# A change to a kernel

A Trainium2 kernel in raw Bass. Each change is traced through the code before it is run; then its result is given, and at the end why.

## The inputs

From the reference program:

~~~python
kernel_name = 'mk_metaformer_d1_conv_nhwc512_r4_15d77f'
_drawn_inputs = setup_inputs
def setup_inputs(seed: int=0):
    np.random.seed(seed)
    _w = jnp.asarray
    def _rec_inputs():
        import jax
        import jax.numpy as jnp
        _gk = jax.random.key(seed)
        x = -0.000125 + 0.9999 * jax.random.normal(jax.random.fold_in(_gk, 1), (16, 16, 16, 128), jnp.float32)
        return x
    x = _rec_inputs()
    def _L0_conv_setup():
        import jax, jax.numpy as jnp
        import numpy as np
        GROUPS = 8
        STRIDES = (1, 1)
        DILATION = (1, 1)
        key = jax.random.key(seed)
        k1, k2, k3 = jax.random.split(key, 3)
        inputs = jax.random.normal(k1, (16, 16, 16, 128), dtype=jnp.float32)
        kernel = jax.random.normal(k2, (3, 3, 128 // GROUPS, 128), dtype=jnp.float32) * 0.05
        bias = jax.random.normal(k3, (128,), dtype=jnp.float32) * 0.05
        return {'inputs': inputs, 'kernel': kernel, 'bias': bias}
    _L0_conv_all = _L0_conv_setup()
    _L0_conv_in = {k: v for k, v in _L0_conv_all.items() if k in ('kernel', 'bias')}
    del _L0_conv_all
    def _L0_ffn_setup():
        import jax, jax.numpy as jnp
        import numpy as np
        B, S, D, H, E, K = (2, 512, 128, 256, 8, 2)
        def _moe(x, router_w, w_gate, w_up, w_down):
            bsz, seq, d = x.shape
            flat = x.reshape(-1, d)
            logits = flat @ router_w.T
            topk_vals, topk_idx = jax.lax.top_k(logits, K)
            topk_w = jax.nn.softmax(topk_vals, axis=-1)
            s = flat.shape[0]
            dense_w = jnp.zeros((s, E), dtype=flat.dtype).at[jnp.arange(s)[:, None], topk_idx].add(topk_w)
            g = jnp.einsum('sd,edh->esh', flat, w_gate)
            u = jnp.einsum('sd,edh->esh', flat, w_up)
            y = jnp.einsum('esh,ehd->esd', jax.nn.silu(g) * u, w_down)
            out = jnp.einsum('esd,se->sd', y, dense_w)
            return out.reshape(bsz, seq, d)
        key = jax.random.key(seed)
        k1, k2, k3, k4, k5 = jax.random.split(key, 5)
        return {'x': jax.random.normal(k1, (B, S, D), dtype=jnp.float32), 'router_w': jax.random.normal(k2, (E, D), dtype=jnp.float32) * D ** (-0.5), 'w_gate': jax.random.normal(k3, (E, D, H), dtype=jnp.float32) * D ** (-0.5), 'w_up': jax.random.normal(k4, (E, D, H), dtype=jnp.float32) * D ** (-0.5), 'w_down': jax.random.normal(k5, (E, H, D), dtype=jnp.float32) * H ** (-0.5)}
    _L0_ffn_all = _L0_ffn_setup()
    _L0_ffn_in = {k: v for k, v in _L0_ffn_all.items() if k in ('router_w', 'w_gate', 'w_up', 'w_down')}
    del _L0_ffn_all
    return {'x': x, 'L0_conv_kernel': _L0_conv_in['kernel'], 'L0_conv_bias': _L0_conv_in['bias'], 'L0_ffn_router_w': _L0_ffn_in['router_w'], 'L0_ffn_w_gate': _L0_ffn_in['w_gate'], 'L0_ffn_w_up': _L0_ffn_in['w_up'], 'L0_ffn_w_down': _L0_ffn_in['w_down']}
def setup_inputs(seed=0):
    import zlib
    import numpy as np
    out = dict(_drawn_inputs(seed))
    spreads = {}
    factors = {}
    for name, (base, spread) in spreads.items():
        noise = np.random.default_rng([zlib.crc32(name.encode()), seed]).standard_normal(out[name].shape)
        drawn = base * np.exp(spread * noise) if base else spread * noise
        out[name] = jnp.asarray(drawn.astype(out[name].dtype))
    for name, factor in factors.items():
        out[name] = (out[name] * factor).astype(out[name].dtype)
    return out
~~~

## The kernel

This version passes the check below. Parts that the changes do not touch are left out, as marked.

~~~python
from contextlib import ExitStack
import numpy as np
import concourse.bass as bass
from concourse import mybir
ALU = mybir.AluOpType
ACT = mybir.ActivationFunctionType
AX = mybir.AxisListType
F32 = mybir.dt.float32
F32R = mybir.dt.float32r
BF16 = mybir.dt.bfloat16
U32 = mybir.dt.uint32
I32 = mybir.dt.int32
P = 128
IMG, HH, WW = 2, 16, 16
PAIRS = HH // 2
N = IMG * HH * WW
TT = N // P
CHUNKS = 8
TOK = CHUNKS * N
E = 8
H = 256
GROUPS = 8
GC = P // GROUPS
CH = 2
HC = P // CH
HG = GROUPS // CH
BANDS = 2 * 3
EPS_CONV, EPS_FFN = 1e-6, 1e-5
BT = 2 * TT
BATCHES = CHUNKS // 2
SETS = [(0, 3), (3, 4)]
NT = [(b1 - b0) * BT for b0, b1 in SETS]
GOFF = [b0 * BT * P for b0, b1 in SETS]
CAP = [nt * P + P for nt in NT]
TILES = [2 * nt + E for nt in NT]
SLOTS = [t // 2 for t in TILES]
FIRST = [sum(SLOTS[:g]) for g in range(len(SETS))]
UNITS = sum(SLOTS)
SET_OF_BATCH = [g for g, (b0, b1) in enumerate(SETS) for _ in range(b0, b1)]
SET_OF_UNIT = [g for g, s in enumerate(SLOTS) for _ in range(s)]
ROW = P + 2
WROW = 2 * 2 * H + 2 * 2 * P
RING = 8
NOWHERE = 1 << 20
PIECE = 4
def metaformer_moe(nc, x_rows, x_cols, conv_k, conv_b, router, expert_w, out):
    zs = [nc.dram_tensor(f"zs{g}", [E * CAP[g] + P, ROW], F32, kind="Internal").ap() for g in range(len(SETS))]
    yb = nc.dram_tensor("yb", [2 * TOK, P], F32, kind="Internal").ap()
    with ExitStack() as ctx:
        def sb(name, shape, dt=F32):
            return ctx.enter_context(nc.sbuf_tensor(name, shape, dt))
        def sem(name):
            return ctx.enter_context(nc.semaphore(name))
# ... lines 54 to 56 left out
        iod = sb("iod", [P, BT, E])
        ecap = sb("ecap", [P, len(SETS), E])
        tri = sb("tri", [P, E, E])
        tile_id, tile_row = sb("tile_id", [P, 1]), sb("tile_row", [P, 1])
# ... lines 61 to 73 left out
        ew = sb("ew", [P, E, 3 * H])
# ... lines 75 to 77 left out
        xc = sb("xc", [P, CHUNKS, N])
# ... lines 79 to 96 left out
        gap, gap_n, th = sb("gap", [P, BT]), sb("gap_n", [P, BT]), sb("th", [P, BT])
        base = sb("base", [P, BATCHES, E])
        place = sb("place", [P, BT, E])
        chosen = sb("chosen", [P, 2, BT, E])
# ... lines 101 to 103 left out
        tri_t, ends = sb("tri_t", [P, E, E]), sb("ends", [P, E])
        passed_by = sb("passed_by", [P, 2, E])
        entry_s = sb("entry_s", [P, 2])
        entry = sb("entry", [P, 2])
        tab = [sb(f"tab{g}", [1, 2 * TILES[g]], I32) for g in range(len(SETS))]
        base_i = [sb(f"base_i{g}", [1, E], I32) for g in range(len(SETS))]
        zt = sb("zt", [P, RING, 2, ROW])
        z_hi = [sb(f"z_hi{b}", [P, 2, P], F32R) for b in range(2)]
        z_lo = [sb(f"z_lo{b}", [P, 2, P], F32R) for b in range(2)]
        sg = [sb(f"sg{b}", [P, 2, H]) for b in range(2)]
        hh = [sb(f"hh{b}", [P, 2, H]) for b in range(2)]
        h_hi = [sb(f"h_hi{b}", [P, 2 * H], F32R) for b in range(2)]
        h_lo = [sb(f"h_lo{b}", [P, 2 * H], F32R) for b in range(2)]
        y_part = [sb(f"y_part{b}", [P, 2, P]) for b in range(2)]
        y = [sb(f"y{b}", [P, 2, P]) for b in range(3)]
        yt = ew[:].rearrange("p e c -> p (e c)")[:, 0:2 * NT[0] * P].rearrange("p (k t c) -> p k t c", k=2, c=P)
        def bank(name, cols=N):
            return ctx.enter_context(nc.psum_tensor(name, [P, cols], F32))
        ps_z0, ps_z1 = bank("ps_z0"), bank("ps_z1")
        ps_gu0, ps_gu1 = bank("ps_gu0", 2 * N), bank("ps_gu1", 2 * N)
        ps_h, ps_y = bank("ps_h"), bank("ps_y")
        ps_x = [ps_z0[:], ps_z1[:]]
        ps_conv = [ps_gu0[:, 0:N], ps_gu0[:, N:2 * N]]
        ps_t = [ps_gu1[:, 0:N], ps_gu1[:, N:2 * N]]
        ps_r = [ps_h[:], ps_y[:]]
        ps_z = [ps_z0[:], ps_z1[:]]
        ps_gu = [ps_gu0[:], ps_gu1[:]]
        x_loaded = [sem(f"x_loaded{n}") for n in range(CHUNKS)]
        xc_loaded = [sem(f"xc_loaded{n}") for n in range(CHUNKS)]
        ck_loaded, bias_loaded, rw_loaded = sem("ck_loaded"), sem("bias_loaded"), sem("rw_loaded")
        ew_loaded = [sem(f"ew_loaded{e}") for e in range(E)]
        ident_zeroed, ident_ready, own_ready = sem("ident_zeroed"), sem("ident_ready"), sem("own_ready")
        pads_zeroed, neghalf_ready, nulls_ready = sem("pads_zeroed"), sem("neghalf_ready"), sem("nulls_ready")
        masks_made, consts_ready, iod_ready = sem("masks_made"), sem("consts_ready"), sem("iod_ready")
        upper_ready = sem("upper_ready")
        ckc_hi_ready, ckc_lo_ready = sem("ckc_hi_ready"), sem("ckc_lo_ready")
# ... lines 140 to 156 left out
        table_step, entry_ready, table_ps_ready, table_ready = (
            sem("table_step"), sem("entry_ready"), sem("table_ps_ready"), sem("table_ready"))
        nulls_stored = [sem(f"nulls_stored{g}") for g in range(len(SETS))]
        zt_loaded = [sem(f"zt_loaded{r}") for r in range(RING)]
        zT_ready, z_hi_ready, z_lo_ready = sem("zT_ready"), sem("z_hi_ready"), sem("z_lo_ready")
# ... lines 162 to 170 left out
        def spread(engine, dst, src, done):
            engine.tensor_tensor(
                dst[:].rearrange("p k (a g o) -> p (k a) g o", a=2, g=HG),
                src.rearrange("p k (g o) -> p k g o", g=1).broadcast_to([P, CH * BANDS * 2, HG, GC]),
                own[:].rearrange("p (k g) o -> p k g o", k=1).broadcast_to([P, CH * BANDS * 2, HG, GC]),
                ALU.mult).then_inc(done, 1)
        def y_uses(u, buf):
            return len([v for v in range(u + 1) if v % 3 == buf])
        @block.sync
        def _(sp):
            def load_x(n):
                sp.dma_start(xt[:, n * TT:(n + 1) * TT, :], x_rows[n]).then_inc(x_loaded[n], 16)
            def load_xc(n):
                sp.dma_start(xc[:, n, :], x_cols[n]).then_inc(xc_loaded[n], 16)
            load_x(0)
            load_x(1)
            load_xc(0)
            for n in range(2, CHUNKS):
                load_x(n)
                load_xc(n - 1)
                sp.dma_start(ew[:, n - 2], expert_w[:, n - 2]).then_inc(ew_loaded[n - 2], 16)
            load_xc(CHUNKS - 1)
            for e in range(CHUNKS - 2, E):
                sp.dma_start(ew[:, e], expert_w[:, e]).then_inc(ew_loaded[e], 16)
            sp.wait_ge(nulls_ready, 2)
            for g in range(len(SETS)):
                sp.dma_start(zs[g][E * CAP[g]:E * CAP[g] + P, :], nulls[:]).then_inc(nulls_stored[g], 16)
            def pad_regions(g):
                sp.wait_ge(table_ready, 2 * g + 2)
                _, ends_at = nc.values_load_multi_w_load_instructions(
                    base_i[g][0:1, :], engines=[mybir.EngineType.SP], min_val=0, max_val=E * CAP[g],
                    skip_runtime_bounds_check_because="a region's count is at most the tokens of the set")
                for e in range(E):
                    sp.dma_start(zs[g][bass.ds(ends_at[e], P), :], nulls[:]).then_inc(nulls_stored[g], 16)
                for b in range(*SETS[g]):
                    sp.wait_ge(scattered[b], 16 * 2 * BT)
                sp.wait_ge(nulls_stored[g], 16 * (E + 1))
            def load_units(first, last):
                g = SET_OF_UNIT[first]
                i = 2 * (first - FIRST[g])
                _, rows = nc.values_load_multi_w_load_instructions(
                    tab[g][0:1, TILES[g] + i:TILES[g] + i + 2 * (last - first)], engines=[mybir.EngineType.SP],
                    min_val=0, max_val=E * CAP[g],
                    skip_runtime_bounds_check_because="the table's rows are clamped to the null tile on the chip")
                for u in range(first, last):
                    if u >= RING:
                        sp.wait_ge(y_stored[(u - RING) % 3], 32 * y_uses(u - RING, (u - RING) % 3))
                    for s in range(2):
                        sp.dma_start(zt[:, u % RING, s, :], zs[g][bass.ds(rows[2 * (u - first) + s], P), :]
                                     ).then_inc(zt_loaded[u % RING], 16)
            def load_set(g, lo, hi):
                for first in range(lo, hi, 4):
                    load_units(first, min(first + 4, hi))
            def gather_rows(g):
                last = FIRST[g] + SLOTS[g] - 1
                for buf in range(3):
                    sp.wait_ge(y_stored[buf], 32 * y_uses(last, buf))
                for b in range(len(SETS) - 1):
                    if g > b:
                        sp.wait_ge(rows_ready, NT[b] // PIECE)
                for k in range(2):
                    lo = k * TOK + GOFF[g]
                    sp.dma_start(yt[:, k, 0:NT[g], :], yb[lo:lo + P * NT[g], :].rearrange("(p t) c -> p t c", p=P)
                                 ).then_inc(yt_loaded[g], 16)
            def store_rows(g):
                before = sum(NT[:g]) // PIECE
                rows = out[GOFF[g]:GOFF[g] + P * NT[g], :].rearrange("(p t) c -> p t c", p=P)
                for i in range(NT[g] // PIECE):
                    sp.wait_ge(rows_ready, before + i + 1)
                    lo = GOFF[g] // P + i * PIECE
                    sp.dma_start(rows[:, i * PIECE:(i + 1) * PIECE, :], xt[:, lo:lo + PIECE, :]
                                 ).then_inc(out_stored, 16)
            pad_regions(0)
            load_set(0, 0, FIRST[1])
            pad_regions(1)
            load_set(1, FIRST[1], FIRST[1] + 8)
            gather_rows(0)
            load_set(1, FIRST[1] + 8, UNITS)
            store_rows(0)
            gather_rows(1)
            store_rows(1)
            sp.wait_ge(out_stored, 16 * TOK // P // PIECE)
        @block.tensor
        def _(pe):
            def keep_warm(times):
                for _ in range(times):
                    nc.tensor.matmul(ps_y[:, 0:P], ident[:], ident[:], start=True, stop=True)
            def transpose_x(n):
                pe.wait_ge(xn_ready, n + 1)
                if n >= 2:
                    pe.wait_ge(pad_lo_ready, n - 1)
                for q in range(TT):
                    last = nc.tensor.transpose(ps_x[n % 2][:, q * P:(q + 1) * P], xn[n % 2][:, q, :], ident[:])
                last.then_inc(xnT_ready, 1)
            def conv(n, h):
                if h == 0:
# ... lines 267 to 270 left out
                for step, (w, v) in enumerate([(ck_hi, pad_hi[n % 2]), (ck_lo, pad_hi[n % 2]), (ck_hi, pad_lo[n % 2])]):
                    if n == 0 and h == 0 and step == 1:
                        pe.wait_ge(ck_lo_ready, 1)
                    if h == 0 and step == 2:
                        pe.wait_ge(pad_lo_ready, n + 1)
                    for k in range(BANDS):
# ... lines 277 to 282 left out
            def rows_and_logits(n):
                b = n // 2
                pe.wait_ge(t_ready, n + 1)
                if n >= 2:
                    pe.wait_ge(t_copied, n - 1)
                for t in range(TT):
                    last = nc.tensor.transpose(ps_t[n % 2][:, t * P:(t + 1) * P], xc[:, n, t * P:(t + 1) * P], ident[:])
                last.then_inc(t_rows_ready, 1)
                if n % 2 == 0 and b >= 2:
                    pe.wait_ge(slots_ready, b - 1)
                for t in range(TT):
                    lo = (n % 2 * TT + t) * E
                    last = nc.tensor.matmul(ps_r[b % 2][:, lo:lo + E], xc[:, n, t * P:(t + 1) * P], rwc[:],
                                            start=True, stop=True)
                last.then_inc(logits_ready, 1)
            def rank(b):
                pe.wait_ge(mask_ready, b + 1)
                dst = ps_r[b % 2][:, BT * E:BT * E + (BT + 1) * E].rearrange("p (t e) -> p t e", e=E)
                nc.tensor.matmul(dst, upper[:], mask[:], start=True, stop=False)
                for t in range(BT):
                    last = nc.tensor.matmul(dst[:, t + 1:BT + 1, :], ones[:],
                                            mask[:, t:t + 1, :].broadcast_to([P, BT - t, E]),
                                            start=False, stop=t == BT - 1)
                last.then_inc(rank_ready, 1)
            def table(g, dst):
                pe.wait_ge(entry_ready, g + 1)
                for c in range(2):
                    last = nc.tensor.matmul(dst[0:1, c * TILES[g]:(c + 1) * TILES[g]], entry[0:TILES[g], c:c + 1],
                                            ident[0:TILES[g], 0:TILES[g]], start=True, stop=True)
                last.then_inc(table_ps_ready, 1)
            def experts_of(first, last):
                g = SET_OF_UNIT[first]
                i = 2 * (first - FIRST[g])
                pe.wait_ge(table_ready, 2 * g + 1)
                _, at = nc.values_load_multi_w_load_instructions(
                    tab[g][0:1, i:i + 2 * (last - first)], engines=[mybir.EngineType.PE],
                    min_val=0, max_val=(E - 1) * WROW,
                    skip_runtime_bounds_check_because="the table's experts are clamped to the last one on the chip")
                return {u: at[2 * (u - first):2 * (u - first) + 2] for u in range(first, last)}
            def transpose_z(u):
                pe.wait_ge(zt_loaded[u % RING], 32 * (u // RING + 1))
                if u >= 2:
                    pe.wait_ge(z_hi_ready, u - 1)
                    pe.wait_ge(z_lo_ready, u - 1)
                for s in range(2):
                    last = nc.tensor.transpose(ps_z[u % 2][:, s * P:(s + 1) * P], zt[:, u % RING, s, 0:P], ident[:])
                last.then_inc(zT_ready, 1)
            def gate_up(u, at):
                pe.wait_ge(z_hi_ready, u + 1)
                pe.wait_ge(z_lo_ready, u + 1)
                if u >= 2:
                    pe.wait_ge(h_ready, u - 1)
                for s in range(2):
                    hi, lo = wall[:, bass.ds(at[s], 2 * H)], wall[:, bass.ds(at[s] + 2 * H, 2 * H)]
                    dst = ps_gu[u % 2][:, s * N:(s + 1) * N]
                    nc.tensor.matmul(dst, z_lo[u % 2][:, s, :], hi, start=True, stop=False)
                    nc.tensor.matmul(dst, z_hi[u % 2][:, s, :], hi, start=False, stop=False)
                    last = nc.tensor.matmul(dst, z_hi[u % 2][:, s, :], lo, start=False, stop=True)
                last.then_inc(gu_ready, 1)
            def transpose_h(u):
                pe.wait_ge(h_ready, u + 1)
                if u >= 1:
                    pe.wait_ge(h_lo_ready, u)
                for q in range(4):
                    last = nc.tensor.transpose(ps_h[:, q * P:(q + 1) * P],
                                               hh[u % 2][:, q // 2, q % 2 * P:(q % 2 + 1) * P], ident[:])
                last.then_inc(hT_ready, 1)
# ... lines 350 to 364 left out
            pe.wait_ge(rw_step, 3)
            nc.tensor.transpose(ps_h[:, 0:E], rw_c[:], ident[0:E, 0:E]).then_inc(rwT_ready, 1)
            keep_warm(4)
            transpose_x(0)
            keep_warm(4)
            pe.wait_ge(ck_hi_ready, 1)
            for n in range(CHUNKS):
                conv(n, 0)
                if n >= 1:
                    if n == 1:
                        pe.wait_ge(rwc_ready, 1)
                    rows_and_logits(n - 1)
                if n + 1 < CHUNKS:
                    transpose_x(n + 1)
                conv(n, 1)
                if n % 2 == 0 and n >= 2:
                    pe.wait_ge(upper_ready, 2)
                    rank(n // 2 - 1)
                if n == CHUNKS - 1:
                    table(0, ps_h[:, 2 * N // 4:N])
            rows_and_logits(CHUNKS - 1)
            at = {}
            pe.wait_ge(pad_lo_ready, CHUNKS)
            pe.wait_ge(relu_ready, CH * CHUNKS)
            pe.wait_ge(w_hi_ready, E)
            pe.wait_ge(w_lo_ready, E)
            transpose_z(0)
            for u in range(UNITS + 2):
                if u < UNITS and (u - FIRST[SET_OF_UNIT[u]]) % 4 == 0:
                    at.update(experts_of(u, min(u + 4, FIRST[SET_OF_UNIT[u]] + SLOTS[SET_OF_UNIT[u]])))
                if u + 1 < UNITS:
                    if u + 1 == 10:
                        pe.wait_ge(z_hi_ready, u)
                        pe.wait_ge(z_lo_ready, u)
                        table(1, ps_z[(u + 1) % 2][:, 2 * P:N])
                    transpose_z(u + 1)
                if u < UNITS:
                    if u == 1:
                        pe.wait_ge(t_copied, CHUNKS)
                    gate_up(u, at[u])
                if u == 1:
                    rank(BATCHES - 1)
                if 1 <= u <= UNITS:
                    transpose_h(u - 1)
                if u >= 2:
                    if u == 2:
                        pe.wait_ge(slots_ready, BATCHES)
                    down(u - 2, at[u - 2])
        @block.scalar
        def _(act):
            def normalise_x(n):
                act.wait_ge(rstd1_ready, n + 1)
                if n >= 2:
                    act.wait_ge(xnT_ready, n - 1)
                out4 = xn[n % 2][:].rearrange("p (h b) (k c) -> p h b k c", h=CH, k=2)
                for t in range(TT):
                    last = nc.scalar.activation(out4[:, :, t // 2, t % 2, :],
# ... lines 422 to 425 left out
            def pad_heads(n):
                act.wait_ge(xnT_ready, n + 1)
                if n >= 2:
                    act.wait_ge(conv_ready, CH * (n - 1))
                for rows, par in parities:
                    nc.scalar.copy(pad_hi[n % 2][rows, :, par:par + PAIRS, 1:1 + WW],
                                   ps_x[n % 2][rows, :].rearrange(banded, q=CH * IMG, j=PAIRS)
                                   ).then_inc(pad_hi_ready, 1)
            def conv_relu(n, h):
# ... lines 435 to 443 left out
            def copy_rows(n):
                act.wait_ge(t_rows_ready, n + 1)
                nc.scalar.copy(xt[:, n * TT:(n + 1) * TT, :].rearrange("p t c -> p (t c)"), ps_t[n % 2]
                               ).then_inc(t_copied, 1)
            def normalise_t(b, half):
                if half == 0:
                    act.wait_ge(rstd2_ready, b + 1)
                    act.wait_ge(t_copied, 2 * b + 2)
                    if b >= 2:
                        act.wait_ge(scattered[b - 2], 16 * 2 * BT)
                for t in range(half * TT, (half + 1) * TT):
                    last = nc.scalar.activation(
                        zr[b % 2][:, t, :, 0:P],
                        xt[:, b * BT + t:b * BT + t + 1, :].broadcast_to([P, 2, P]),
                        ACT.Identity, bias=nmr2[b % 2][:, t:t + 1], scale=rstd2[b % 2][:, t:t + 1])
                last.then_inc(z_ready, 1)
            def pair_weight(b):
                act.wait_ge(gap_ready, b + 1)
                if b >= 1:
                    act.wait_ge(w_ready, b)
                nc.scalar.activation(th[:], gap_n[:], ACT.Tanh, scale=0.5).then_inc(th_ready, 1)
            def weight_heads(e):
                act.wait_ge(ew_loaded[e], 16)
                nc.scalar.copy(wall3[:, e, 0:2 * H], ew[:, e, 0:2 * H])
                nc.scalar.copy(wall3[:, e, 4 * H:6 * H].rearrange("p (j k c) -> p j k c", j=2, k=2)[:, :, 0, :],
                               ew[:, e, 2 * H:3 * H].rearrange("p (j c) -> p j c", j=2)).then_inc(w_hi_ready, 1)
            def z_heads(u):
                act.wait_ge(zT_ready, u + 1)
                if u >= 2:
                    act.wait_ge(gu_ready, u - 1)
                nc.scalar.copy(z_hi[u % 2][:].rearrange("p s c -> p (s c)"), ps_z[u % 2][:, 0:2 * P]
                               ).then_inc(z_hi_ready, 1)
            def silu(u):
                act.wait_ge(gu_ready, u + 1)
                if u >= 2:
                    act.wait_ge(h_ready, u - 1)
                nc.scalar.activation(sg[u % 2][:], ps_gu[u % 2].rearrange("p (s c) -> p s c", s=2)[:, :, 0:H], ACT.Silu
                                     ).then_inc(sg_ready, 1)
            def h_heads(u):
                act.wait_ge(hT_ready, u + 1)
                if u >= 2:
                    act.wait_ge(yps_ready, u - 1)
                nc.scalar.copy(h_hi[u % 2][:], ps_h[:]).then_inc(h_hi_ready, 1)
            def y_tails(u):
                act.wait_ge(yps_ready, u + 1)
# ... lines 489 to 504 left out
            for n in range(CHUNKS + 1):
                if n >= 1:
                    conv_relu(n - 1, 1)
                if 1 <= n and n + 1 < CHUNKS:
                    normalise_x(n + 1)
                if n < CHUNKS:
                    conv_relu(n, 0)
                if n + 1 < CHUNKS:
                    pad_heads(n + 1)
                if n >= 1:
                    copy_rows(n - 1)
                if n < 4:
                    weight_heads(2 * n)
                    weight_heads(2 * n + 1)
                if n >= 2 and n < CHUNKS:
                    if n % 2 == 0:
                        pair_weight(n // 2 - 1)
                    normalise_t(n // 2 - 1, n % 2)
            z_heads(0)
            for u in range(UNITS + 2):
                if u + 1 < UNITS:
                    z_heads(u + 1)
                if u < UNITS:
                    silu(u)
                if u == 0:
                    pair_weight(BATCHES - 1)
                if u <= 1:
                    normalise_t(BATCHES - 1, u)
                if 1 <= u <= UNITS:
                    h_heads(u - 1)
                if u >= 2:
                    y_tails(u - 2)
        @block.vector
        def _(dve):
            def stats_x(n):
                dve.wait_ge(x_loaded[n], 16)
                if n >= 1:
                    dve.wait_ge(mv1_ready, n)
                for t in range(TT):
                    nc.vector.bn_stats(bn1[:, t, :], xt[:, n * TT + t, :]).then_inc(bn1_ready, 1)
                dve.wait_ge(bn1_ready, (n + 1) * TT)
                if n >= 2:
                    dve.wait_ge(rstd1_ready, n - 1)
                for t in range(TT):
                    last = nc.vector.bn_aggr(mv1[n % 2][:, t, :], bn1[:, t, :])
                last.then_inc(mv1_ready, 1)
            def pad_tails(n):
                for rows, par in parities:
                    dve.wait_ge(pad_hi_ready, 2 * n + par + 1)
                    part = (rows, slice(None), slice(par, par + PAIRS), slice(1, 1 + WW))
                    last = nc.vector.tensor_tensor(pad_lo[n % 2][part],
                                                   ps_x[n % 2][rows, :].rearrange(banded, q=CH * IMG, j=PAIRS),
                                                   pad_hi[n % 2][part].bitcast(F32), ALU.subtract)
                last.then_inc(pad_lo_ready, 1)
            def residual(n):
                dve.wait_ge(relu_ready, CH * n + 2)
                dve.wait_ge(xc_loaded[n], 16)
                nc.vector.tensor_tensor(xc[:, n, :], relu[n % 2][:], xc[:, n, :], ALU.add).then_inc(t_ready, 1)
            def stats_t(n):
                b = n // 2
                dve.wait_ge(t_copied, n + 1)
                if n >= 1:
                    dve.wait_ge(mv2_ready, n)
                for t in range(TT):
                    nc.vector.bn_stats(bn2[:, t, :], xt[:, n * TT + t, :]).then_inc(bn2_ready, 1)
                dve.wait_ge(bn2_ready, (n + 1) * TT)
                if b >= 2:
                    dve.wait_ge(rstd2_ready, b - 1)
                for t in range(TT):
                    last = nc.vector.bn_aggr(mv2[b % 2][:, n % 2 * TT + t, :], bn2[:, t, :])
                last.then_inc(mv2_ready, 1)
            def over_experts(v):
                return v.rearrange("p (t o) -> p t o", o=1).broadcast_to([P, BT, E])
            TOP_STEPS = 10
            def top_two(b):
                s = b * TOP_STEPS
                logits = ps_r[b % 2][:, 0:BT * E].rearrange("p (t e) -> p t e", e=E)
                dve.wait_ge(logits_ready, 2 * b + 2)
                nc.vector.tensor_reduce(mx[:], logits, AX.X, ALU.max).then_inc(top_step, 1)
                dve.wait_ge(top_step, s + 1)
                nc.vector.tensor_tensor(is_top[:], logits, over_experts(mx[:]), ALU.is_equal).then_inc(top_step, 1)
                dve.wait_ge(top_step, s + 2)
                nc.vector.tensor_tensor(score[:], is_top[:], iod[:], ALU.mult).then_inc(top_step, 1)
                dve.wait_ge(top_step, s + 3)
                nc.vector.tensor_reduce(best[:], score[:], AX.X, ALU.max).then_inc(top_step, 1)
                dve.wait_ge(top_step, s + 4)
                nc.vector.tensor_tensor(oh[:, 0], iod[:], over_experts(best[:]), ALU.is_equal).then_inc(top_step, 1)
                dve.wait_ge(top_step, s + 5)
                nc.vector.scalar_tensor_tensor(rest[:], oh[:, 0], -1e30, logits, ALU.mult, ALU.add
                                               ).then_inc(top_step, 1)
                dve.wait_ge(top_step, s + 6)
                nc.vector.tensor_reduce(mx2[:], rest[:], AX.X, ALU.max).then_inc(top_step, 1)
                dve.wait_ge(top_step, s + 7)
                nc.vector.tensor_tensor(is_top2[:], rest[:], over_experts(mx2[:]), ALU.is_equal).then_inc(top_step, 1)
                nc.vector.tensor_tensor(gap[:], mx[:], mx2[:], ALU.subtract).then_inc(gap_made, 1)
                dve.wait_ge(top_step, s + 8)
                nc.vector.tensor_tensor(score2[:], is_top2[:], iod[:], ALU.mult).then_inc(top_step, 1)
                dve.wait_ge(top_step, s + 9)
                nc.vector.tensor_reduce(best2[:], score2[:], AX.X, ALU.max).then_inc(top_step, 1)
                dve.wait_ge(top_step, s + 10)
                nc.vector.tensor_tensor(oh[:, 1], iod[:], over_experts(best2[:]), ALU.is_equal).then_inc(oh2_ready, 1)
                dve.wait_ge(oh2_ready, b + 1)
                if b >= 1:
                    dve.wait_ge(rank_ready, b)
                nc.vector.tensor_tensor(mask[:, 0:BT, :], oh[:, 0], oh[:, 1], ALU.add).then_inc(mask_ready, 1)
            def scale_gap(b):
                dve.wait_ge(gap_made, b + 1)
                dve.wait_ge(rstd2_ready, b + 1)
                nc.vector.tensor_tensor(gap_n[:], gap[:], rstd2[b % 2][:], ALU.mult).then_inc(gap_ready, 1)
            def slots(b):
                g = SET_OF_BATCH[b]
                ranks = ps_r[b % 2][:, BT * E:BT * E + (BT + 1) * E].rearrange("p (t e) -> p t e", e=E)
                start = ecap[:, g, :] if b == SETS[g][0] else base[:, b - 1, :]
                if b != SETS[g][0]:
                    dve.wait_ge(base_ready, b)
                dve.wait_ge(rank_ready, b + 1)
                nc.vector.tensor_tensor(place[:], ranks[:, 0:BT, :],
                                        start.rearrange("p (o e) -> p o e", o=1).broadcast_to([P, BT, E]), ALU.add
                                        ).then_inc(slot_step, 1)
                nc.vector.tensor_tensor(base[:, b, :], ranks[:, BT, :], start, ALU.add).then_inc(base_ready, 1)
                dve.wait_ge(slot_step, 3 * b + 1)
                for k in range(2):
                    last = nc.vector.tensor_tensor(chosen[:, k], oh[:, k], place[:], ALU.mult)
                last.then_inc(slot_step, 1)
                dve.wait_ge(slot_step, 3 * b + 2)
                nc.vector.tensor_reduce(slot_f[:].rearrange("p k t -> p (k t)"),
                                        chosen[:].rearrange("p k t e -> p (k t) e"), AX.X, ALU.add
                                        ).then_inc(slot_step, 1)
                dve.wait_ge(slot_step, 3 * b + 3)
                if b >= 2:
                    dve.wait_ge(scattered[b - 2], 16 * 2 * BT)
                nc.vector.tensor_copy(slot[b % 2][:], slot_f[:]).then_inc(slots_ready, 1)
            def write_weights(b):
                dve.wait_ge(th_ready, b + 1)
                if b >= 2:
                    dve.wait_ge(scattered[b - 2], 16 * 2 * BT)
                nc.vector.tensor_scalar(zr[b % 2][:, :, 0, P + 1], th[:], 0.5, 0.5, ALU.mult, ALU.add)
                nc.vector.tensor_scalar(zr[b % 2][:, :, 1, P + 1], th[:], -0.5, 0.5, ALU.mult, ALU.add
                                        ).then_inc(w_ready, 1)
            TABLE_STEPS = 8
            def table(g):
                s, last_b = g * TABLE_STEPS, SETS[g][1] - 1
                dve.wait_ge(base_ready, last_b + 1)
                nc.vector.tensor_tensor(count[:], base[:, last_b, :], ecap[:, g, :], ALU.subtract).then_inc(table_step, 1)
                nc.vector.tensor_copy(base_i[g][:], base[0:1, last_b, :]).then_inc(table_ready, 1)
                dve.wait_ge(table_step, s + 1)
                nc.vector.tensor_scalar(tiles_a[:], count[:], 1.0 / P, 127.0 / 256, ALU.mult, ALU.add
                                        ).then_inc(table_step, 1)
                dve.wait_ge(table_step, s + 2)
                nc.vector.tensor_scalar(tiles[:], tiles_a[:], 8388608.0, 8388608.0, ALU.add, ALU.subtract
                                        ).then_inc(table_step, 1)
                dve.wait_ge(table_step, s + 3)
                nc.vector.tensor_tensor(tri_t[:], tri[:],
                                        tiles[:].rearrange("p (o e) -> p o e", o=1).broadcast_to([P, E, E]), ALU.mult
                                        ).then_inc(table_step, 1)
                nc.vector.tensor_scalar(skip[:], tiles[:], -float(P), float(CAP[g]), ALU.mult, ALU.add
                                        ).then_inc(table_step, 1)
                dve.wait_ge(table_step, s + 5)
                nc.vector.tensor_reduce(ends[:], tri_t[:], AX.X, ALU.add).then_inc(table_step, 1)
                dve.wait_ge(table_step, s + 6)
                nc.vector.tensor_scalar(passed_by[:, 0], ends[:], tile_id[:], float(WROW), ALU.is_le, ALU.mult)
                nc.vector.scalar_tensor_tensor(passed_by[:, 1], ends[:], tile_id[:], skip[:], ALU.is_le, ALU.mult
                                               ).then_inc(table_step, 1)
                dve.wait_ge(table_step, s + 7)
                nc.vector.tensor_reduce(entry_s[:], passed_by[:], AX.X, ALU.add).then_inc(table_step, 1)
                dve.wait_ge(table_step, s + 8)
                if g >= 1:
                    dve.wait_ge(table_ps_ready, g)
                nc.vector.tensor_scalar(entry[:, 0:1], entry_s[:, 0:1], float((E - 1) * WROW), None, ALU.min)
                nc.vector.tensor_scalar(entry[:, 1:2], entry_s[:, 1:2], tile_row[:], float(E * CAP[g]),
                                        ALU.add, ALU.min).then_inc(entry_ready, 1)
            def table_row(g, src):
                dve.wait_ge(table_ps_ready, g + 1)
                nc.vector.tensor_copy(tab[g][:], src[0:1, 0:2 * TILES[g]]).then_inc(table_ready, 1)
            def z_tails(u):
                dve.wait_ge(z_hi_ready, u + 1)
                if u >= 2:
                    dve.wait_ge(gu_ready, u - 1)
                nc.vector.tensor_tensor(z_lo[u % 2][:].rearrange("p s c -> p (s c)"), ps_z[u % 2][:, 0:2 * P],
                                        z_hi[u % 2][:].rearrange("p s c -> p (s c)").bitcast(F32), ALU.subtract
                                        ).then_inc(z_lo_ready, 1)
            def gated(u):
                dve.wait_ge(sg_ready, u + 1)
                if u >= 2:
                    dve.wait_ge(hT_ready, u - 1)
                nc.vector.tensor_tensor(hh[u % 2][:], ps_gu[u % 2].rearrange("p (s c) -> p s c", s=2)[:, :, H:2 * H],
                                        sg[u % 2][:], ALU.mult).then_inc(h_ready, 1)
            def h_tails(u):
                dve.wait_ge(h_hi_ready, u + 1)
                if u >= 2:
                    dve.wait_ge(yps_ready, u - 1)
                nc.vector.tensor_tensor(h_lo[u % 2][:], ps_h[:], h_hi[u % 2][:].bitcast(F32), ALU.subtract
                                        ).then_inc(h_lo_ready, 1)
            def y_rows(u):
                dve.wait_ge(y_part_ready, u + 1)
                if u >= 3:
                    dve.wait_ge(y_stored[u % 3], 32 * y_uses(u - 3, u % 3))
                for s in range(2):
                    last = nc.vector.scalar_tensor_tensor(y[u % 3][:, s, :], ps_y[:, s * H:s * H + P],
                                                          zt[:, u % RING, s, P + 1:P + 2], y_part[u % 2][:, s, :],
                                                          ALU.mult, ALU.add)
                last.then_inc(y_ready, 1)
            def add_rows(g, i):
                before = sum(NT[:g]) // PIECE
                lo = GOFF[g] // P + i * PIECE
                rows = xt[:, lo:lo + PIECE, :]
                dve.wait_ge(yt_loaded[g], 32)
                nc.vector.tensor_tensor(rows, rows, yt[:, 0, i * PIECE:(i + 1) * PIECE, :], ALU.add
                                        ).then_inc(first_added, 1)
                dve.wait_ge(first_added, before + i + 1)
                nc.vector.tensor_tensor(rows, rows, yt[:, 1, i * PIECE:(i + 1) * PIECE, :], ALU.add
                                        ).then_inc(rows_ready, 1)
            dve.wait_ge(rw_loaded, 16)
            nc.vector.tensor_reduce(rw_sum[:], rw[:], AX.X, ALU.add).then_inc(rw_step, 1)
            dve.wait_ge(rw_step, 1)
            nc.vector.tensor_scalar(rw_mean[:], rw_sum[:], 1.0 / P, None, ALU.mult).then_inc(rw_step, 1)
            dve.wait_ge(rw_step, 2)
            nc.vector.tensor_scalar(rw_c[:], rw[:], rw_mean[:], None, ALU.subtract).then_inc(rw_step, 1)
            dve.wait_ge(ck_loaded, 16)
            nc.vector.tensor_copy(ckc_hi[:], ck[:]).then_inc(ckc_hi_ready, 1)
            dve.wait_ge(ckc_hi_ready, 1)
            nc.vector.tensor_tensor(ckc_lo[:], ck[:], ckc_hi[:].bitcast(F32), ALU.subtract).then_inc(ckc_lo_ready, 1)
            stats_x(0)
            dve.wait_ge(own_ready, 4)
            spread(nc.vector, ck_hi, ckc_hi[:].bitcast(F32), ck_hi_ready)
            dve.wait_ge(rwT_ready, 1)
            nc.vector.tensor_copy(rwc[:], ps_h[:, 0:E]).then_inc(rwc_ready, 1)
            stats_x(1)
            dve.wait_ge(pads_zeroed, 4)
            pad_tails(0)
            dve.wait_ge(masks_made, 4)
            nc.vector.tensor_copy(ones[:], ones_f[:]).then_inc(upper_ready, 1)
            nc.vector.tensor_copy(upper[:], upper_f[:]).then_inc(upper_ready, 1)
            dve.wait_ge(iod_ready, 8)
            for n in range(CHUNKS):
                if n >= 1:
                    residual(n - 1)
                if n + 2 < CHUNKS:
                    stats_x(n + 2)
                if n >= 1:
                    stats_t(n - 1)
                if n + 1 < CHUNKS:
                    pad_tails(n + 1)
                if n >= 2 and n % 2 == 0:
                    top_two(n // 2 - 1)
                    scale_gap(n // 2 - 1)
                if n >= 3 and n % 2 == 1:
                    slots(n // 2 - 1)
                    write_weights(n // 2 - 1)
                if n == CHUNKS - 1:
                    table(0)
            residual(CHUNKS - 1)
            table_row(0, ps_h[:, 2 * N // 4:N])
            stats_t(CHUNKS - 1)
            z_tails(0)
            for u in range(UNITS + 2):
                if u + 1 < UNITS:
                    if u + 1 == 10:
                        dve.wait_ge(z_hi_ready, u + 2)
                        table_row(1, ps_z[(u + 1) % 2][:, 2 * P:N])
                    z_tails(u + 1)
                if u < UNITS:
                    gated(u)
                if u == 0:
                    top_two(BATCHES - 1)
                    scale_gap(BATCHES - 1)
                if 1 <= u <= UNITS:
                    h_tails(u - 1)
                if u == 1:
                    slots(BATCHES - 1)
                    write_weights(BATCHES - 1)
                if u >= 2:
                    y_rows(u - 2)
                if u == 3:
                    table(1)
                if u >= UNITS - NT[0] // PIECE and u < UNITS:
                    add_rows(0, u - (UNITS - NT[0] // PIECE))
            for i in range(NT[1] // PIECE):
                add_rows(1, i)
        @block.gpsimd
        def _(pool):
            def rstd_x(n):
                mv = mv1[n % 2]
                pool.wait_ge(mv1_ready, n + 1)
                if n >= 1:
                    pool.wait_ge(rstd1_ready, n)
                nc.gpsimd.tensor_scalar(ve1[:], mv[:, :, 1], 1.0, EPS_CONV, ALU.mult, ALU.add).then_inc(rstd1_step, 1)
                nc.gpsimd.tensor_scalar(nm1[:], mv[:, :, 0], -1.0, 0.0, ALU.mult, ALU.add).then_inc(rstd1_step, 1)
                pool.wait_ge(rstd1_step, 3 * n + 2)
                if n >= 2:
                    pool.wait_ge(xn_ready, n - 1)
                nc.gpsimd.tensor_tensor(rstd1[n % 2][:], ve1[:], neghalf[:, 0:TT], ALU.pow).then_inc(rstd1_step, 1)
                pool.wait_ge(rstd1_step, 3 * n + 3)
                nc.gpsimd.tensor_tensor(nmr1[n % 2][:], nm1[:], rstd1[n % 2][:], ALU.mult).then_inc(rstd1_ready, 1)
            def rstd_t(b):
                mv = mv2[b % 2]
                pool.wait_ge(mv2_ready, 2 * b + 2)
                if b >= 1:
                    pool.wait_ge(rstd2_ready, b)
                nc.gpsimd.tensor_scalar(ve2[:], mv[:, :, 1], 1.0, EPS_FFN, ALU.mult, ALU.add).then_inc(rstd2_step, 1)
                nc.gpsimd.tensor_scalar(nm2[:], mv[:, :, 0], -1.0, 0.0, ALU.mult, ALU.add).then_inc(rstd2_step, 1)
                pool.wait_ge(rstd2_step, 3 * b + 2)
                if b >= 2:
# ... lines 808 to 812 left out
            def row_ids(b):
                g = SET_OF_BATCH[b]
                if b >= 2:
                    pool.wait_ge(scattered[b - 2], 16 * 2 * BT)
                nc.gpsimd.iota(zr[b % 2][:, :, :, P].bitcast(I32), pattern=[[1, BT], [TOK, 2]],
                               base=GOFF[g] + (b - SETS[g][0]) * BT, channel_multiplier=NT[g]
                               ).then_inc(ids_ready, 1)
# ... lines 820 to 832 left out
            def weight_tails(e):
                pool.wait_ge(w_hi_ready, e + 1)
                nc.gpsimd.tensor_tensor(wall3[:, e, 2 * H:4 * H], ew[:, e, 0:2 * H],
                                        wall3[:, e, 0:2 * H].bitcast(F32), ALU.subtract)
                down4 = wall3[:, e, 4 * H:6 * H].rearrange("p (j k c) -> p j k c", j=2, k=2)
                nc.gpsimd.tensor_tensor(down4[:, :, 1, :], ew[:, e, 2 * H:3 * H].rearrange("p (j c) -> p j c", j=2),
                                        down4[:, :, 0, :].bitcast(F32), ALU.subtract).then_inc(w_lo_ready, 1)
            def combine_rows(u):
                pool.wait_ge(y_ready, u + 1)
                for s in range(2):
                    nc.gpsimd.indirect_dma_start(
                        yb, bass.IndirectOffsetOnAxis(zt[:, u % RING, s, P:P + 1].bitcast(U32), 0),
                        y[u % 3][:, s, :], None, bounds_check=2 * TOK - 1, oob_is_err=False
                    ).then_inc(y_stored[u % 3], 16)
# ... lines 847 to 858 left out
            pool.wait_ge(own_ready, 3)
            nc.gpsimd.tensor_tensor(own[:], own8[:, 0:HG], own8[:, HG:GROUPS], ALU.add).then_inc(own_ready, 1)
            for pad in (pad_hi[0], pad_lo[0], pad_hi[1], pad_lo[1]):
                nc.gpsimd.memset(pad[:].bitcast(F32), 0.0).then_inc(pads_zeroed, 1)
# ... lines 863 to 873 left out
            nc.gpsimd.affine_select(out=tri[:], in_=tri[:], compare_op=ALU.is_ge, fill=0.0, base=0,
                                    pattern=[[1, E], [-1, E]], channel_multiplier=0).then_inc(iod_ready, 1)
            nc.gpsimd.iota(iod[:], pattern=[[0, BT], [-1, E]], base=E, channel_multiplier=0,
                           allow_small_or_imprecise_dtypes=True).then_inc(iod_ready, 1)
            for g in range(len(SETS)):
                nc.gpsimd.iota(ecap[:, g, :], pattern=[[CAP[g], E]], base=0, channel_multiplier=0,
                               allow_small_or_imprecise_dtypes=True).then_inc(iod_ready, 1)
            nc.gpsimd.iota(tile_id[:], pattern=[[0, 1]], base=0, channel_multiplier=1,
                           allow_small_or_imprecise_dtypes=True).then_inc(iod_ready, 1)
            nc.gpsimd.iota(tile_row[:], pattern=[[0, 1]], base=0, channel_multiplier=P,
                           allow_small_or_imprecise_dtypes=True).then_inc(iod_ready, 1)
            nc.gpsimd.memset(mask[:, BT, :], 0.0).then_inc(iod_ready, 1)
            nc.gpsimd.memset(gap[:], 0.0).then_inc(iod_ready, 1)
            nc.gpsimd.memset(nulls[:], 0.0).then_inc(nulls_ready, 1)
            pool.wait_ge(nulls_ready, 1)
# ... lines 889 to 909 left out
def kernel(x, L0_conv_kernel, L0_conv_bias, L0_ffn_router_w, L0_ffn_w_gate, L0_ffn_w_up, L0_ffn_w_down):
# ... lines 911 to 918 left out
    arrays = {
# ... lines 920 to 922 left out
        "conv_b": np.tile(np.asarray(L0_conv_bias).reshape(CH, HC).T, (2, 1)),
# ... lines 924 to 929 left out
    args = [nc.dram_tensor(k, a.shape, mybir.dt.from_np(a.dtype), kind="ExternalInput").ap()
            for k, a in arrays.items()]
    out = nc.dram_tensor("out", [TOK, P], F32, kind="ExternalOutput").ap()
    metaformer_moe(nc, *args, out)
    rows = run_bass_kernel_spmd(nc, [arrays], core_ids=[0]).results[0]["out"]
# ... lines 935 to 937 left out
~~~

## The check

Each version is built for the chip and then run in the instruction-level simulator with its race detector on. The run must end, and the outputs must be finite and agree with the reference within bounds. A version can fail by a data race, a semaphore race, a deadlock, NaN or inf, wrong values, a read of memory that it has not written, or a refusal by the build. The simulator fills memory that was never written with NaN and refuses most reads of bytes that still belong to an earlier tile.

## Change 1, to the kernel above

~~~diff
--- before.py
+++ after.py
@@ -28,7 +28,7 @@
 EPS_CONV, EPS_FFN = 1e-6, 1e-5
 BT = 2 * TT
 BATCHES = CHUNKS // 2
-SETS = [(0, 3), (3, 4)]
+SETS = [(0, 4)]
 NT = [(b1 - b0) * BT for b0, b1 in SETS]
 GOFF = [b0 * BT * P for b0, b1 in SETS]
 CAP = [nt * P + P for nt in NT]
@@ -116,7 +116,8 @@
         h_lo = [sb(f"h_lo{b}", [P, 2 * H], F32R) for b in range(2)]
         y_part = [sb(f"y_part{b}", [P, 2, P]) for b in range(2)]
         y = [sb(f"y{b}", [P, 2, P]) for b in range(3)]
-        yt = ew[:].rearrange("p e c -> p (e c)")[:, 0:2 * NT[0] * P].rearrange("p (k t c) -> p k t c", k=2, c=P)
+        yt = [ew[:].rearrange("p e c -> p (e c)")[:, 0:NT[0] * P].rearrange("p (t c) -> p t c", c=P),
+              xc[:].rearrange("p n (t c) -> p (n t) c", c=P)]
         def bank(name, cols=N):
             return ctx.enter_context(nc.psum_tensor(name, [P, cols], F32))
         ps_z0, ps_z1 = bank("ps_z0"), bank("ps_z1")
@@ -230,7 +231,7 @@
                         sp.wait_ge(rows_ready, NT[b] // PIECE)
                 for k in range(2):
                     lo = k * TOK + GOFF[g]
-                    sp.dma_start(yt[:, k, 0:NT[g], :], yb[lo:lo + P * NT[g], :].rearrange("(p t) c -> p t c", p=P)
+                    sp.dma_start(yt[k], yb[lo:lo + P * NT[g], :].rearrange("(p t) c -> p t c", p=P)
                                  ).then_inc(yt_loaded[g], 16)
             def store_rows(g):
                 before = sum(NT[:g]) // PIECE
@@ -241,14 +242,9 @@
                     sp.dma_start(rows[:, i * PIECE:(i + 1) * PIECE, :], xt[:, lo:lo + PIECE, :]
                                  ).then_inc(out_stored, 16)
             pad_regions(0)
-            load_set(0, 0, FIRST[1])
-            pad_regions(1)
-            load_set(1, FIRST[1], FIRST[1] + 8)
+            load_set(0, 0, UNITS)
             gather_rows(0)
-            load_set(1, FIRST[1] + 8, UNITS)
             store_rows(0)
-            gather_rows(1)
-            store_rows(1)
             sp.wait_ge(out_stored, 16 * TOK // P // PIECE)
         @block.tensor
         def _(pe):
@@ -313,7 +309,7 @@
             def experts_of(first, last):
                 g = SET_OF_UNIT[first]
                 i = 2 * (first - FIRST[g])
-                pe.wait_ge(table_ready, 2 * g + 1)
+                pe.wait_ge(table_ready, 2 * g + 2)
                 _, at = nc.values_load_multi_w_load_instructions(
                     tab[g][0:1, i:i + 2 * (last - first)], engines=[mybir.EngineType.PE],
                     min_val=0, max_val=(E - 1) * WROW,
@@ -380,9 +376,9 @@
                 if n % 2 == 0 and n >= 2:
                     pe.wait_ge(upper_ready, 2)
                     rank(n // 2 - 1)
-                if n == CHUNKS - 1:
-                    table(0, ps_h[:, 2 * N // 4:N])
             rows_and_logits(CHUNKS - 1)
+            rank(BATCHES - 1)
+            table(0, ps_h[:, 2 * N // 4:N])
             at = {}
             pe.wait_ge(pad_lo_ready, CHUNKS)
             pe.wait_ge(relu_ready, CH * CHUNKS)
@@ -393,17 +389,11 @@
                 if u < UNITS and (u - FIRST[SET_OF_UNIT[u]]) % 4 == 0:
                     at.update(experts_of(u, min(u + 4, FIRST[SET_OF_UNIT[u]] + SLOTS[SET_OF_UNIT[u]])))
                 if u + 1 < UNITS:
-                    if u + 1 == 10:
-                        pe.wait_ge(z_hi_ready, u)
-                        pe.wait_ge(z_lo_ready, u)
-                        table(1, ps_z[(u + 1) % 2][:, 2 * P:N])
                     transpose_z(u + 1)
                 if u < UNITS:
                     if u == 1:
                         pe.wait_ge(t_copied, CHUNKS)
                     gate_up(u, at[u])
-                if u == 1:
-                    rank(BATCHES - 1)
                 if 1 <= u <= UNITS:
                     transpose_h(u - 1)
                 if u >= 2:
@@ -520,16 +510,15 @@
                     if n % 2 == 0:
                         pair_weight(n // 2 - 1)
                     normalise_t(n // 2 - 1, n % 2)
+            pair_weight(BATCHES - 1)
+            normalise_t(BATCHES - 1, 0)
+            normalise_t(BATCHES - 1, 1)
             z_heads(0)
             for u in range(UNITS + 2):
                 if u + 1 < UNITS:
                     z_heads(u + 1)
                 if u < UNITS:
                     silu(u)
-                if u == 0:
-                    pair_weight(BATCHES - 1)
-                if u <= 1:
-                    normalise_t(BATCHES - 1, u)
                 if 1 <= u <= UNITS:
                     h_heads(u - 1)
                 if u >= 2:
@@ -709,10 +698,10 @@
                 lo = GOFF[g] // P + i * PIECE
                 rows = xt[:, lo:lo + PIECE, :]
                 dve.wait_ge(yt_loaded[g], 32)
-                nc.vector.tensor_tensor(rows, rows, yt[:, 0, i * PIECE:(i + 1) * PIECE, :], ALU.add
+                nc.vector.tensor_tensor(rows, rows, yt[0][:, i * PIECE:(i + 1) * PIECE, :], ALU.add
                                         ).then_inc(first_added, 1)
                 dve.wait_ge(first_added, before + i + 1)
-                nc.vector.tensor_tensor(rows, rows, yt[:, 1, i * PIECE:(i + 1) * PIECE, :], ALU.add
+                nc.vector.tensor_tensor(rows, rows, yt[1][:, i * PIECE:(i + 1) * PIECE, :], ALU.add
                                         ).then_inc(rows_ready, 1)
             dve.wait_ge(rw_loaded, 16)
             nc.vector.tensor_reduce(rw_sum[:], rw[:], AX.X, ALU.add).then_inc(rw_step, 1)
@@ -751,36 +740,26 @@
                 if n >= 3 and n % 2 == 1:
                     slots(n // 2 - 1)
                     write_weights(n // 2 - 1)
-                if n == CHUNKS - 1:
-                    table(0)
             residual(CHUNKS - 1)
+            stats_t(CHUNKS - 1)
+            top_two(BATCHES - 1)
+            scale_gap(BATCHES - 1)
+            slots(BATCHES - 1)
+            write_weights(BATCHES - 1)
+            table(0)
             table_row(0, ps_h[:, 2 * N // 4:N])
-            stats_t(CHUNKS - 1)
             z_tails(0)
             for u in range(UNITS + 2):
                 if u + 1 < UNITS:
-                    if u + 1 == 10:
-                        dve.wait_ge(z_hi_ready, u + 2)
-                        table_row(1, ps_z[(u + 1) % 2][:, 2 * P:N])
                     z_tails(u + 1)
                 if u < UNITS:
                     gated(u)
-                if u == 0:
-                    top_two(BATCHES - 1)
-                    scale_gap(BATCHES - 1)
                 if 1 <= u <= UNITS:
                     h_tails(u - 1)
-                if u == 1:
-                    slots(BATCHES - 1)
-                    write_weights(BATCHES - 1)
                 if u >= 2:
                     y_rows(u - 2)
-                if u == 3:
-                    table(1)
-                if u >= UNITS - NT[0] // PIECE and u < UNITS:
-                    add_rows(0, u - (UNITS - NT[0] // PIECE))
-            for i in range(NT[1] // PIECE):
-                add_rows(1, i)
+            for i in range(NT[0] // PIECE):
+                add_rows(0, i)
         @block.gpsimd
         def _(pool):
             def rstd_x(n):
~~~

### Trace

1. The diff, hunk by hunk.
   - `SETS` becomes `[(0, 4)]`, which moves `NT`, `GOFF`, `CAP`, `TILES`, `SLOTS`, `FIRST`, `UNITS` and every `range(len(SETS))`.
   - `yt` becomes a list of two views, one over `ew` and one over `xc`.
   - `gather_rows` writes `yt[k]`.
   - SP tail: one `pad_regions(0)`, one `load_set(0, 0, UNITS)`, one gather and one store.
   - `experts_of` waits `table_ready` at `2 * g + 2`.
   - PE: `rank(3)` and `table(0, ...)` move after `rows_and_logits(7)`; `table(1, ...)` and the in-loop `rank` go.
   - ACT: `pair_weight(3)` and `normalise_t(3, 0/1)` move ahead of `z_heads(0)`.
   - DVE: `add_rows` reads `yt[0]` and `yt[1]`; the batch 3 work moves ahead of the unit loop, with `table(0)` now after it; `table(1)` and the interleaved `add_rows` go.
   - GpSimd: no hunk.

2. The new constants. TT = 512/128 = 4, BT = 8, BATCHES = 4. NT = [32], GOFF = [0], CAP = [32·128 + 128] = [4224], TILES = [72], SLOTS = [36], FIRST = [0], UNITS = 36. Before: NT = [24, 8], TILES = [56, 24], UNITS = 40. `tab0` is [1, 144], and `entry[0:72, c:c+1]` with `ident[0:72, 0:72]` stays inside 128 partitions. The table output takes 144 of the 256 columns `ps_h[:, 256:512]`, within one 2 KiB bank. `zs0` has 8·4224 + 128 = 33920 rows; the largest start, E·CAP = 33792, plus 128 ends exactly there. No printed `FIRST[1]` or `NT[1]` remains. Shapes close.

3. The views. `ew` holds 8·768 = 6144 floats a partition and `yt[0]` takes 32·128 = 4096. `xc` holds 8·512 = 4096, and "p n (t c) -> p (n t) c" gives [128, 32, 128]. Both match their 4096 rows of `yb`, `yb[lo:lo + 4096]`, in the "(p t) c" order.
   Can the gather land on `xc` while it is still read? Its last readers are the PE transposes and logits of chunk 7. Logits raise `logits_ready`, which `top_two(3)` awaits; that leads through `slots_ready` to scatter, loads and at last `y_stored`, which `gather_rows` awaits for all three buffers. `ew` is read by `weight_heads` and `weight_tails`, and PE waits `w_hi_ready` and `w_lo_ready` at E before any unit. Ordered.

4. `table_ready`. In `table(0)` the `base_i` copy adds 1 and `table_row` adds 1, so 2 in all. SP waits 2 and PE now waits 2·0 + 2 = 2. That value is met only when both are done, so the stricter count is sound with a single set.

5. The moved tail. PE `rank(3)` waits `mask_ready` 4. DVE reaches that through `residual(7)`, `stats_t(7)` (needs `t_copied` 8, from ACT's `copy_rows(7)` at n = 8), then `top_two(3)` (needs `logits_ready` 8, raised just before `rank(3)`). `slots(3)` waits `rank_ready` 4. `write_weights(3)` waits `th_ready` 4 from ACT's `pair_weight(3)`, which waits `gap_ready` 4 from `scale_gap(3)`. `table(0)` waits `base_ready` 4 and PE's `table` waits `entry_ready` 1. No cycle among PE, ACT and DVE shows here.

6. GpSimd in that tail. SP's `pad_regions(0)` now waits `scattered[b]` for b = 0..3 before any unit loads, where set 0 formerly needed b = 0..2 only. If Pool reaches `combine_rows(0)` before it dispatches batch 3, a cycle arises: `y_ready` needs a load, which needs `scattered[3]`. The Pool main sequence lies in lines left out, so this stays open.

7. Counts that depend on `len(SETS)`. Three semaphores are looked at here.
   - `nulls_stored[g]`: 1 + E stores, each 16, awaited at 16·(E + 1) = 144. It closes per set.
   - `yt_loaded[0]`: two DMAs of 16, awaited at 32. It closes.
   - `iod_ready`: DVE does `dve.wait_ge(iod_ready, 8)` just before its chunk loop. The constant is literal and no hunk touches it.

8. `iod_ready` increments as printed: `affine_select` on `tri` 1; `iota` on `iod` 1; `for g in range(len(SETS))` over `ecap`, 1 each; `tile_id` 1; `tile_row` 1; `memset(mask[:, BT, :])` 1; `memset(gap[:])` 1.
   Before: 1 + 1 + 2 + 1 + 1 + 1 + 1 = 8, equal to the wait. After: `len(SETS)` is 1, so 1 + 1 + 1 + 1 + 1 + 1 + 1 = 7.

9. Could a left-out line supply the eighth? Lines 863 to 873 and 889 to 909 are not printed, but the passing version constrains them. `gap` is memset by GpSimd as the last printed increment and then written by DVE in `top_two`, while `mask[:, BT, :]` is read by `rank`. A printed wait ordering DVE's write of `gap` after that memset is the 8. With a ninth increment ahead of that memset, 8 could be reached without it. The printed eight account for the constant exactly, and the diff adds none.

10. What follows from 7 against 8. DVE stops after `upper_ready`, before chunk 0's loop body. Then `residual(0)`, `stats_x(2)` and `pad_tails(1)` never run. `t_ready` stays 0, so PE's `rows_and_logits(0)` at n = 1 never proceeds; PE is in fact held even sooner, since conv of chunk 1 needs the tails of chunk 1. ACT's `normalise_x(2)` needs `rstd1_ready` 3, which needs `mv1_ready` 3 from `stats_x(2)`. SP finishes its plain loads and sits at `pad_regions(0)` on `table_ready` 2. Nobody else raises `iod_ready`, so nothing frees DVE.

11. Anything met before that point? The code run up to there (x loads, normalisation of chunks 0 and 1, conv of chunk 0) is unchanged. The shrunken tables reduce SBUF use slightly, and the new views are ordinary access patterns, so no printed line suggests a build refusal.

12. Weighing. The `iod_ready` wait of 8 against seven increments holds on every schedule and is met early in the run. The possible cycle over `scattered[3]` in step 6 would come later and belongs to the same class. The moved table, rank and gather accesses hold up on the printed lines. The forecast is a hang with DVE stuck at `dve.wait_ge(iod_ready, 8)`.

Verdict before the run: it deadlocks (chance of passing: 4 in 100).

### Result

The version deadlocked.

~~~text
DeadlockException: Deadlock detected!
simulate(): machine quiescent with 17 timeline(s) still parked — deadlock:
  Core 0: DVE is stuck at I-4821 (EventSemaphore, just before kernel.py:533): iod_ready (Sem135) is 7 and must be >= 8. Everything found on this core that adds to it has run; PL I-5770 (Memset, kernel.py:865) is the last in program order.
  Core 0: PL is stuck at I-5777 (EventSemaphore, just before kernel.py:770): mv1_ready (Sem147) is 2 and must be >= 3. DVE I-4831 (BNStatsAggregate, kernel.py:538) would add 1, but comes 9 instructions after I-4821, where DVE is stuck; 5 more instructions would add to it.
  Core 0: ACT is stuck at I-4120 (EventSemaphore, just before kernel.py:411): rstd1_ready (Sem149) is 2 and must be >= 3. PL I-5784 (TensorTensor, kernel.py:777) would add 1, but comes 5 instructions after I-5777, where PL is stuck; 5 more instructions would add to it.
  Core 0:
~~~

## Trying a fix

Steps 7 to 10 found this fault. The first stuck line is DVE's: `iod_ready` is 7 and must be >= 8, because `SETS` now has one entry. The wait must follow `len(SETS)`. PL's `mv1_ready` and ACT's `rstd1_ready` stalls follow; the message is then cut.

~~~diff
--- before.py
+++ after.py
@@ -725,5 +725,5 @@
             nc.vector.tensor_copy(ones[:], ones_f[:]).then_inc(upper_ready, 1)
             nc.vector.tensor_copy(upper[:], upper_f[:]).then_inc(upper_ready, 1)
-            dve.wait_ge(iod_ready, 8)
+            dve.wait_ge(iod_ready, 6 + len(SETS))
             for n in range(CHUNKS):
                 if n >= 1:
~~~

Six fixed increments plus one `ecap` iota per set give 7 for one set, so the patched wait is met and still covers every constant, `gap` included. The printed waits of the moved batch 3 work and of `table(0)` close. The remaining risk is Pool's left-out order: if `combine_rows(0)` precedes the scatter of batch 3, SP's wait on `scattered[3]` deadlocks. `rstd_t(3)` must already precede it, so a pass is likelier. Chance of passing: 77 in 100.

The patched version passed the check.

The pass confirms that the wait was the only thing that stopped this version, and that the forecast's cycle over `scattered[3]` does not arise in the simulator; the patched version was not run on a chip. The patch cures the fault. It adds no order beyond the increments that exist, gives up no part of the change, and the printed lines show no other wait to mend. The moved batch 3 work was tested only together with the rest.

## Why change 1 failed

The deciding rule comes from the code's arithmetic: a wait for more than all increments together can supply never ends. The Trainium skill's page on debugging hangs lists unsatisfiable semaphore waits as a cause of hangs, so a chip would likely hang at this wait too (not run). Before the change the second entry of `SETS` protected the literal, because its pass of the `ecap` loop supplied one of the eight increments needed.

The trace in hindsight. The forecast of a deadlock was right. Step 8 decided it by counting the increments before and after the change, and step 10 named DVE as the blocked engine and what ACT lacks; both hold.

Step 6 left open a cycle through `scattered[3]`, resting on Pool lines left out. The patched version passed, so that cycle does not occur in the simulator. Step 3's chain through scatter also rested on left-out lines, and step 10's place for SP is not in the printed part of the message. The moved rank, table and gather are in the patched version as well.

To carry over. When a change alters the length of a list that loops run over, recount every literal semaphore wait whose increments come wholly or partly from such a loop, even where no hunk touches the wait or the increments.
